# A change to a kernel

A Trainium2 kernel in raw Bass. Each change is traced through the code before it is run; then its result is given, and at the end why.

## The inputs

From the reference program:

~~~python
kernel_name = 'mk_macaron_d1_jaxref_r8_bf0d4b'
_drawn_inputs = setup_inputs
def setup_inputs(seed: int=0):
    np.random.seed(seed)
    _w = jnp.asarray
    def _L0_attn_setup():
        import jax, jax.numpy as jnp
        import numpy as np
        DIM = 128
        HEADS = 16
        HEAD_DIM = 64
        WINDOW = 64
        key = jax.random.key(seed)
        ks = jax.random.split(key, 9)
        s = lambda fan_in: 1.0 / np.sqrt(fan_in)
        x = jax.random.normal(ks[0], (2, 256, DIM), dtype=jnp.float32)
        W1 = jax.random.uniform(ks[1], (DIM, DIM), jnp.float32, -s(DIM), s(DIM))
        b1 = jax.random.uniform(ks[2], (DIM,), jnp.float32, -s(DIM), s(DIM))
        W2 = jax.random.uniform(ks[3], (DIM, DIM), jnp.float32, -s(DIM), s(DIM))
        b2 = jax.random.uniform(ks[4], (DIM,), jnp.float32, -s(DIM), s(DIM))
        Wg = jax.random.uniform(ks[5], (3 * HEADS * HEAD_DIM, DIM), jnp.float32, -s(DIM), s(DIM))
        bg = jax.random.uniform(ks[6], (3 * HEADS * HEAD_DIM,), jnp.float32, -s(DIM), s(DIM))
        Wo = jax.random.uniform(ks[7], (DIM, HEADS * HEAD_DIM), jnp.float32, -s(HEADS * HEAD_DIM), s(HEADS * HEAD_DIM))
        bo = jax.random.uniform(ks[8], (DIM,), jnp.float32, -s(HEADS * HEAD_DIM), s(HEADS * HEAD_DIM))
        return {'x': x, 'W1': W1, 'b1': b1, 'W2': W2, 'b2': b2, 'Wg': Wg, 'bg': bg, 'Wo': Wo, 'bo': bo}
    _L0_attn_in = _L0_attn_setup()
    def _L0_ffn_setup():
        import jax, jax.numpy as jnp
        import numpy as np
        DIM = 128
        HIDDEN = 384
        SCALE = 1.0 / 127.0
        def _dequant(w_int, dtype):
            return w_int.astype(dtype) * jnp.asarray(SCALE, dtype)
        key = jax.random.key(seed)
        k_x, k_g, k_u, k_d = jax.random.split(key, 4)
        x = jax.random.normal(k_x, (4, 256, DIM), dtype=jnp.float32)
        w_gate = jax.random.randint(k_g, (HIDDEN, DIM), -127, 128, dtype=jnp.int32)
        w_up = jax.random.randint(k_u, (HIDDEN, DIM), -127, 128, dtype=jnp.int32)
        w_down = jax.random.randint(k_d, (DIM, HIDDEN), -127, 128, dtype=jnp.int32)
        return {'x': x, 'w_gate': w_gate, 'w_up': w_up, 'w_down': w_down}
    _L0_ffn_in = _L0_ffn_setup()
    _d = {'L0_attn_x': _L0_attn_in['x'], 'L0_attn_W1': _L0_attn_in['W1'], 'L0_attn_b1': _L0_attn_in['b1'], 'L0_attn_W2': _L0_attn_in['W2'], 'L0_attn_b2': _L0_attn_in['b2'], 'L0_attn_Wg': _L0_attn_in['Wg'], 'L0_attn_bg': _L0_attn_in['bg'], 'L0_attn_Wo': _L0_attn_in['Wo'], 'L0_attn_bo': _L0_attn_in['bo'], 'L0_ffn_w_gate': _L0_ffn_in['w_gate'], 'L0_ffn_w_up': _L0_ffn_in['w_up'], 'L0_ffn_w_down': _L0_ffn_in['w_down']}
    _x0 = _d['L0_attn_x']
    _d['L0_attn_x'] = jax.random.normal(jax.random.fold_in(jax.random.key(seed), 1), (4, 1024, 128), dtype=_x0.dtype)
    del _x0
    return _d
def setup_inputs(seed=0):
    import zlib
    import numpy as np
    out = dict(_drawn_inputs(seed))
    spreads = {}
    factors = {'L0_attn_W1': 8.0,
     'L0_attn_b1': 8.0,
     'L0_attn_W2': 8.0,
     'L0_attn_b2': 8.0,
     'L0_attn_Wg': 8.0,
     'L0_attn_bg': 8.0,
     'L0_attn_Wo': 8.0,
     'L0_attn_bo': 8.0}
    for name, (base, spread) in spreads.items():
        noise = np.random.default_rng([zlib.crc32(name.encode()), seed]).standard_normal(out[name].shape)
        drawn = base * np.exp(spread * noise) if base else spread * noise
        out[name] = jnp.asarray(drawn.astype(out[name].dtype))
    for name, factor in factors.items():
        out[name] = (out[name] * factor).astype(out[name].dtype)
    return out
~~~

## The kernel

This version passes the check below. Parts that the changes do not touch are left out, as marked.

~~~python
from contextlib import ExitStack
import concourse.bass as bass
from concourse import mybir
F32 = mybir.dt.float32
F32R = mybir.dt.float32r
BF16 = mybir.dt.bfloat16
I32 = mybir.dt.int32
ALU = mybir.AluOpType
ACT = mybir.ActivationFunctionType
AX = mybir.AxisListType
P = 128
BANK = 512
MASKED = -3.0e38
EPS = 1e-5
class Tally:
    def __init__(self, sem, events, step=1):
        self.sem, self.events, self.step = sem, list(events), step
        self.per_pass = len(self.events) * step
    def after(self, event, turn):
        return (turn + 1) * self.per_pass + (self.events.index(event) + 1) * self.step
    def before(self, event, turn):
        return turn * self.per_pass + (self.events.index(event) + 1) * self.step
def macaron(nc, x, w1t, b1, w2t, b2, wqkvt, bqk, bv, wot, bo, wgatet, wupt, wdownt, out):
    TOK, D = x.shape
    BATCH, N = 4, TOK // 4
    DH, WINDOW = 64, 64
    PAIRS = wot.shape[0] // P
    TURNS = BATCH * PAIRS
    HID = wgatet.shape[1]
    HB = HID // P
    FS = 1.0 / 127.0
    CH = 512
    CHUNKS = TOK // CH
    CT = CH // P
    assert D == P and N == 1024 and CH == BANK
    STEPS = N // P
# ... lines 37 to 42 left out
    T_LAG, PV_LAG = 3, 5
    HEADS = "AB"
    SCORE = (0, 2)
    TRANSPOSED = (4, 5)
    ATTEND = 6
    MISC = 7
    ATTEND_AT = {5: 0, 7: 1, 1: 2, 3: 3}
    OUTPUTS = {6: "o0", 0: "o1", 2: "o2", 4: "o3"}
    JOBS = {1: "v0", 2: "k0", 3: "v1", 4: "k1", 5: "q0", 6: "q1"}
    FIRST = {"k0": 4, "k1": 5, "q0": 6, "q1": 3}
    JOB_ORDER = list(JOBS.values())
    T_BANK = {"ln1": 1, "ln2": 7}
    DOWN = 0
    WORK = 7
    hidden_keys = [(q * P + WINDOW, w) for q, w in zip(at_step, width)]
    EARLY = [lo >= BANK for lo, _ in hidden_keys]
    with ExitStack() as ctx:
        def sb(name, shape, dt=F32):
            return ctx.enter_context(nc.sbuf_tensor(name, shape, dt))
        def sem(name):
            return ctx.enter_context(nc.semaphore(name))
# ... lines 64 to 69 left out
        bqk_sb = sb("bqk_sb", [P, PAIRS, 2])
        bv_sb = sb("bv_sb", [P, PAIRS])
# ... lines 72 to 77 left out
        xres = sb("xres", [P, TOK // P * D])
# ... lines 79 to 87 left out
        wq_sb = probs[3][:].rearrange("p h n -> p (h n)")[:, 0:PAIRS * P]
# ... lines 89 to 96 left out
        LNS = ["ln1", "ln2"]
        xn = {"ln1": [sb(f"xn_ln1{k}", [P, CT, D]) for k in range(2)], "ln2": [sb("xn_ln2", [P, CT, D])]}
        stats = {ln: [sb(f"stats_{ln}{k}", [P, CT, 6]) for k in range(2)] for ln in LNS}
        mv = {ln: [sb(f"mv_{ln}{k}", [P, CT, 2]) for k in range(3)] for ln in LNS}
        rstd = {ln: [sb(f"rstd_{ln}{k}", [P, CT]) for k in range(3)] for ln in LNS}
# ... lines 102 to 105 left out
        wk_raw = vs[1][:].rearrange("p k d -> p (k d)")
        w_parts = (kt[1], kt[0])
        h_parts = qt[1]
        h_dram = nc.dram_tensor("h_split", [P, 2, TOK], F32, kind="Internal").ap()
        w_dram = nc.dram_tensor("w_split", [P, 2, 2, PAIRS * P], F32, kind="Internal").ap()
# ... lines 111 to 115 left out
        bvx = vs[0]
        banks = ctx.enter_context(nc.psum_tensor("banks", [P, 8, BANK], F32))
        ints_loaded = sem("ints_loaded")
        x_loaded = [sem(f"x_loaded{k}") for k in range(3)]
        loaded = sem("loaded")
# ... lines 121 to 124 left out
        bq_scaled = sem("bq_scaled")
        bvx_ready = sem("bvx_ready")
# ... lines 127 to 130 left out
        w_high = sem("w_high")
        w_low = sem("w_low")
        w_stored = sem("w_stored")
# ... lines 134 to 137 left out
        def phase(name, lns):
            t = Phase()
            T = lambda n, ev, step=1: Tally(sem(f"{name}_{n}"), ev, step)
# ... lines 141 to 159 left out
        pa, pd = phase("a", LNS), phase("d", LNS[:1])
        T = lambda n, ev, step=1: Tally(sem(n), ev, step)
# ... lines 162 to 170 left out
        def taker(c, g):
            return int(g == 2) if c % 2 else g % 2
# ... lines 173 to 198 left out
        def done(eng, tally, event, t):
            if t >= 0:
                eng.wait_ge(tally.sem, tally.after(event, t))
        def chunk(t):
            return slice(t * CH, (t + 1) * CH)
        def give_credits(eng, name):
            for t in credits[name]:
                eng.sem_inc(t.sem, t.per_pass)
        def half(h):
            return slice(DH * h, DH * h + DH)
        def back(i, c, lag):
            return (i, c - lag) if c >= lag else (i - 1, c - lag + STEPS)
        def two_back(i, c):
            p = c // 2
            return (p - 2, i) if p >= 2 else (p + 2, i - 1)
        def last_pair(i, p):
            return (p - 1, i) if p else (STEPS // 2 - 1, i - 1)
        def job_turn(job, i):
            return i + 1 if job[0] in "kq" else i - 1 if job in ("o1", "o2", "o3") else i
        def runs(job, carry, more):
            return more if job[0] in "kq" else carry or job not in ("o1", "o2", "o3")
        block = ctx.enter_context(nc.Block())
        @block.sync
        def _(sp):
# ... lines 223 to 227 left out
            for dst, src in ((iload[:, 0:HID], wgatet), (iload[:, HID:2 * HID], wupt),
                             (iload[:, 2 * HID:3 * HID].rearrange("p (j n) -> p j n", j=HB), wdownt.rearrange("(j p) n -> p j n", p=P))):
                sp.dma_start(dst, src).then_inc(ints_loaded, 16)
            for k in (1, 2):
                sp.dma_start(resident[:, x_parts[k], :], x_src[:, x_parts[k], :]).then_inc(x_loaded[k], 16)
            for dst, src in (
                (w1_sb[:], w1t), (w2_sb[:], w2t), (b1_sb[:], b1), (b2_sb[:], b2),
                (bqk_sb[:], bqk.rearrange("p (g t) -> p g t", t=2)), (bv_sb[:], bv),
                (wo_sb[:], wot.rearrange("(g p) n -> p g n", p=P)), (bo_row[:], bo), (wq_sb, wqkvt[:, 0:PAIRS * P]), (wk_raw, wqkvt[:, PAIRS * P:2 * PAIRS * P]),
            ):
                sp.dma_start(dst, src).then_inc(loaded, 16)
            w_src = wqkvt.rearrange("p (t g n) -> p t g n", t=3, n=P)
            def load_slots(n, r):
                h_at = sp.snap((n // PAIRS) * N) if not isinstance(n, int) else 0
                g_at = sp.snap(n % PAIRS) if not isinstance(n, int) else n
                if not isinstance(n, int):
                    sp.wait_ge(proj_v.sem, proj_v.after("v1", n - 2))
                    sp.wait_ge(qk_done.sem, qk_done.after("q1", n - 2))
                if not (isinstance(n, int) and n == 0):
                    sp.wait_ge(slots.sem, slots.after("b", n - 1))
                sp.dma_start(hslot[r][:], h_sb[:, bass.ds(h_at, N)]).then_inc(slots.sem, 16)
                sp.dma_start(wslot[r][:, 2 - 2 * r, :].unsqueeze(1), w_src[:, 2, bass.ds(g_at, 1), :]).then_inc(slots.sem, 16)
                sp.dma_start(bslot[r][:].unsqueeze(1), bqk_sb[:, bass.ds(g_at, 1), :]).then_inc(slots.sem, 16)
            def store_rows(t):
                sp.wait_ge(pa.h_low.sem, pa.h_low.after("h", t))
                for k in range(2):
                    sp.dma_start(h_dram[:, k, chunk(t)], h_parts[k][:, t % 2 * CH:(t % 2 + 1) * CH].bitcast(F32)).then_inc(h_stored[t % 2], 16)
            def load_parts(n):
                h_at = sp.snap((n // PAIRS) * N) if not isinstance(n, int) else 0
                g_at = sp.snap((n % PAIRS) * P) if not isinstance(n, int) else n * P
                if not isinstance(n, int):
                    sp.wait_ge(proj_qk.sem, proj_qk.after("q1", n - 1))
                    sp.wait_ge(parts.sem, parts.after("w", n - 2))
                for k in range(2):
                    sp.dma_start(hsplit[k].bitcast(F32), h_dram[:, k, bass.ds(h_at, N)]).then_inc(parts.sem, 16)
                sp.dma_start(wsplit[:].bitcast(F32), w_dram[:, :, :, bass.ds(g_at, P)]).then_inc(parts.sem, 16)
            sp.wait_ge(bq_scaled, 2)
            for j, src in enumerate((wq_sb, wk_raw)):
                sp.dma_start(wslot[0][:, j, :], src[:, 0:P]).then_inc(first_slot, 16)
            for j in range(2):
                sp.wait_ge(w_low, j + 1)
                for k in range(2):
                    sp.dma_start(w_dram[:, j, k, :], w_parts[j][k][:].bitcast(F32)).then_inc(w_stored, 16)
            store_rows(0)
            store_rows(1)
            sp.wait_ge(pa.h.sem, pa.h.after("h", N // CH - 1))
            load_slots(0, 0)
            load_slots(1, 1)
            for t in range(2, CHUNKS - 2):
                store_rows(t)
            sp.wait_ge(pa.gu.sem, pa.gu.after(f"u{HB - 1}", CHUNKS - 1))
            sp.wait_ge(w_stored, 16 * 4)
            for k in range(2):
                sp.wait_ge(h_stored[k], 16 * (CHUNKS - 2))
            load_parts(1)
            for t in range(CHUNKS - 2, CHUNKS):
                store_rows(t)
            for k in range(2):
                sp.wait_ge(h_stored[k], 16 * CHUNKS)
            def value_halves(n, r):
                sp.wait_ge(v_done.sem, v_done.after("v1", n))
                sp.wait_ge(attended.sem, attended.after(STEPS // 2 - 1, n - 1))
                for h in range(2):
                    sp.dma_start(vh[half(h), :, half(h)], vs[r][0:DH, 1:STEPS, half(h)]).then_inc(halves.sem, 16)
            sp.wait_ge(zeroed, 1)
            sp.wait_ge(pa.h.sem, pa.h.after("h", CHUNKS - 1))
# ... lines 294 to 301 left out
            with sp.Fori(0, CHUNKS) as t:
                at = sp.snap(t * CT)
                sp.wait_ge(pd.x1.sem, pd.x1.after("x", t))
                sp.dma_start(out_dst[:, bass.ds(at, CT), :], resident[:, bass.ds(at, CT), :]).then_inc(stored, 16)
            sp.wait_ge(stored, 16 * CHUNKS)
        @block.gpsimd
        def _(pool):
# ... lines 309 to 318 left out
            def rstd_of(ph, ln, t):
                done(pool, ph.stat[ln], f"a{CT - 1}", t)
                done(pool, ph.norm[ln], "n3", t - 3)
                pool.sem_inc(idle, 1)
                nc.gpsimd.tensor_scalar(veps[ln][:], mv[ln][t % 3][:, :, 1], EPS, None, ALU.add).then_inc(ph.rstd[ln].sem, 1)
                done(pool, ph.rstd[ln], "e", t)
                nc.gpsimd.tensor_tensor(rstd[ln][t % 3][:], veps[ln][:], mhalf[:], ALU.pow).then_inc(ph.rstd[ln].sem, 1)
            def layernorm(ph, t):
                done(pool, ph.rstd["ln1"], "r", t)
                done(pool, ph.tr["ln1"], "t", t - 2)
                pool.sem_inc(idle, 1)
                for k in range(CT):
                    nc.gpsimd.tensor_scalar(xn["ln1"][t % 2][:, k, :], xres[:, t * CH + k * D:t * CH + (k + 1) * D], mv["ln1"][t % 3][:, k, 0:1],
                                            rstd["ln1"][t % 3][:, k:k + 1], ALU.subtract, ALU.mult).then_inc(ph.norm["ln1"].sem, 1)
            def add_bias(t):
                if t == 0:
                    pool.wait_ge(bo_done, 2)
                done(pool, pa.norm["ln2"], "n3", t)
                here = xres[:, chunk(t)].rearrange("p (k d) -> p k d", d=D)
                nc.gpsimd.tensor_tensor(here, here, bo_all[:].unsqueeze(1).to_broadcast([P, CT, P]), ALU.add).then_inc(pa.biased.sem, 1)
            def feed_forward(ph):
                for t in range(3):
                    rstd_of(ph, "ln1", t)
                    if t < 2:
                        layernorm(ph, t)
                if ph is pa:
                    nc.gpsimd.memset(vh[:], 0.0).then_inc(zeroed, 1)
                for t in range(CHUNKS + 2):
                    if ph is pa and 0 <= t - 2 < CHUNKS:
                        rstd_of(pa, "ln2", t - 2)
                    if t + 2 < CHUNKS:
                        layernorm(ph, t + 2)
                    if ph is pa and 0 <= t - 2 < CHUNKS:
                        add_bias(t - 2)
                    if t + 3 < CHUNKS:
                        rstd_of(ph, "ln1", t + 3)
            feed_forward(pa)
            def normalise(c, i):
                pool.wait_ge(inverted.sem, inverted.after(c, i))
                pool.sem_inc(idle, 1)
                for h in range(2):
                    here = probs[c][:, h, 0:fulls[c] * P]
                    last = nc.gpsimd.tensor_scalar(here, here, recips[:, c, h:h + 1], None, ALU.mult)
                    if shared[c]:
                        last = nc.gpsimd.tensor_scalar(ends[c][:, half(h)], probs[c][:, h, fulls[c] * P:width[c]], recips[:, c, h:h + 1], None, ALU.mult)
                    last.then_inc(normed.sem, 1)
            with pool.Fori(0, TURNS) as i:
                for c in range(STEPS):
                    normalise(c, i)
            feed_forward(pd)
        @block.scalar
        def _(act):
            give_credits(act, "scalar")
            def queries_keys(name, n, r, bank=MISC):
                kind, j = name[0], int(name[1])
                act.wait_ge(proj_qk.sem, proj_qk.after(name, n))
                nc.scalar.activation((qt if kind == "q" else kt)[r][0][:, j * BANK:(j + 1) * BANK], banks[:, bank, :], ACT.Identity,
                                     bias=bslot[r][:, 0:1] if kind == "q" else bslot[r][:, 1:2]).then_inc(qk_high.sem, 1)
            def copy_transposed(ph, ln, t):
                done(act, ph.tr[ln], "t", t)
                if ln == "ln1":
                    done(act, ph.gu, f"u{HB - 1}", t - 2)
                    nc.scalar.activation(xth[t % 2][:, 0, :], banks[:, T_BANK[ln], :], ACT.Copy).then_inc(ph.copied[ln].sem, 1)
                else:
                    done(act, ph.m1, "m", t - 1)
                    nc.scalar.activation(x2t[:], banks[:, T_BANK[ln], :], ACT.Copy).then_inc(ph.copied[ln].sem, 1)
            def silus(ph, t):
                for j in range(HB):
                    done(act, ph.gu, f"g{j}", t)
                    done(act, ph.hid, f"h{j}", t - 1)
                    nc.scalar.activation(gated[:, j, :], banks[:, 1 + j, :], ACT.Silu, scale=FS).then_inc(ph.silu.sem, 1)
            def inner(t):
                done(act, pa.m1, "m", t)
                done(act, pa.m2, "m", t - 1)
                nc.scalar.activation(y1[:], banks[:, T_BANK["ln2"], :], ACT.Silu, bias=b1_sb[:]).then_inc(pa.y1.sem, 1)
            def hidden_state(t):
                done(act, pa.m2, "m", t)
                nc.scalar.activation(h_sb[:, chunk(t)], banks[:, T_BANK["ln2"], :], ACT.Identity, bias=b2_sb[:]).then_inc(pa.h.sem, 1)
                act.wait_ge(pa.h.sem, pa.h.after("h", t))
                if t >= 2:
                    act.wait_ge(h_stored[t % 2], 16 * 2 * (t // 2))
                nc.scalar.activation(h_parts[0][:, t % 2 * CH:(t % 2 + 1) * CH], h_sb[:, chunk(t)], ACT.Copy).then_inc(pa.h_high.sem, 1)
            def weight_parts():
                act.wait_ge(bq_scaled, 2)
                act.wait_ge(loaded, 16 * 10)
                for j, src in enumerate((wq_sb, wk_raw)):
                    nc.scalar.activation(w_parts[j][0][:], src, ACT.Copy).then_inc(w_high, 1)
            def feed_forward(ph):
                if ph is pa:
                    copy_transposed(ph, "ln1", 0)
                for t in range(CHUNKS + 3):
                    if t < CHUNKS:
                        silus(ph, t)
                    if ph is pa and t == 0:
                        act.wait_ge(bo_done, 1)
                        nc.scalar.activation(bo_all[:], banks[:, WORK, 0:P], ACT.Copy).then_inc(bo_done, 1)
                    if ph is pa and t == 1:
                        weight_parts()
                    if ph is pa and 0 <= t - 3 < CHUNKS:
                        hidden_state(t - 3)
                    if t + 1 < CHUNKS:
                        copy_transposed(ph, "ln1", t + 1)
                    if ph is pa and 0 <= t - 2 < CHUNKS:
                        if t - 2 == CHUNKS - 1:
                            queries_keys("q0", 0, 0, FIRST["q0"])
                        copy_transposed(pa, "ln2", t - 2)
                        if t - 2 == CHUNKS - 2:
                            act.wait_ge(w_stored, 16 * 4)
                            queries_keys("k0", 0, 0, FIRST["k0"])
                        if t - 2 == CHUNKS - 1:
                            queries_keys("q1", 0, 0, FIRST["q1"])
                        inner(t - 2)
                        if t - 2 == CHUNKS - 2:
                            queries_keys("k1", 0, 0, FIRST["k1"])
                        if t - 2 == CHUNKS - 1:
                            act.wait_ge(pa.y1.sem, pa.y1.after("y", t - 2))
                            nc.scalar.activation(spare[:], b1_sb[:], ACT.Exp, scale=0.0).then_inc(table, 1)
            feed_forward(pa)
            def exps(c, i):
                act.wait_ge(turned.sem, turned.after((c, groups[c] - 1), i - 1))
                for h in range(2):
                    act.wait_ge(maxed.sem, maxed.after(f"{c}{HEADS[h]}", i))
                    src = banks[:, SCORE[h]:SCORE[h] + 2, :].rearrange("p b n -> p (b n)")[:, 0:width[c]]
                    nc.scalar.activation(probs[c][:, h, :], src, ACT.Exp, bias=negmax[:, c, h:h + 1],
                                         accum_out=sums[:, c, h:h + 1]).then_inc(exped.sem, 1)
            def take(c, g, i):
                act.wait_ge(turned.sem, turned.after((c, g), i))
                act.wait_ge(attended.sem, attended.after(*two_back(i, c)))
                w = min(4, turns_in[c] - 4 * g)
                nc.scalar.activation(probst[c // 2 % 2][:, 4 * g:4 * g + w, c % 2 * P:(c % 2 + 1) * P],
                                     banks[:, TRANSPOSED[g % 2], 0:w * P].rearrange("p (t q) -> p t q", q=P), ACT.Copy).then_inc(taken[0].sem, 1)
            def attention_out(p, i):
                act.wait_ge(attended.sem, attended.after(p, i))
                act.wait_ge(wo_done.sem, wo_done.after(f"o{p}", i - 1))
                nc.scalar.activation(attn[:, p, :], banks[:, ATTEND, 0:2 * P], ACT.Copy).then_inc(attn_out.sem, 1)
            def step(c, i, r, carry=True, more=True):
                ti, tc = back(i, c, T_LAG)
                turning = carry or c >= T_LAG
                mine = [g for g in range(groups[tc]) if turning and taker(tc, g) == 0]
                for g in mine:
                    if g < 2:
                        take(tc, g, ti)
                exps(c, i)
                if c in ATTEND_AT and (carry or c >= PV_LAG):
                    for g in mine:
                        if g >= 2:
                            take(tc, g, ti)
                    attention_out(ATTEND_AT[c], i if c >= PV_LAG else i - 1)
                job = JOBS.get(c, "none")
                if job[0] in "kq" and runs(job, carry, more):
                    queries_keys(job, job_turn(job, i), 1 - r if job_turn(job, 0) else r)
                if c not in ATTEND_AT or not (carry or c >= PV_LAG):
                    for g in mine:
                        if g >= 2:
                            take(tc, g, ti)
            for c in range(STEPS):
                if c == 1:
                    for k in range(2):
                        act.wait_ge(h_stored[k], 16 * CHUNKS)
                step(c, 0, 0, carry=False)
            with act.Fori(0, TURNS // 2 - 1) as i2:
                for c in range(STEPS):
                    step(c, i2 * 2 + 1, 1)
                for c in range(STEPS):
                    step(c, i2 * 2 + 2, 0)
            for c in range(STEPS):
                step(c, TURNS - 1, 1, more=False)
            for c in range(PV_LAG):
                if c < T_LAG:
# ... lines 488 to 490 left out
                if c == 2:
                    copy_transposed(pd, "ln1", 0)
                if c in ATTEND_AT:
                    attention_out(ATTEND_AT[c], TURNS - 1)
            feed_forward(pd)
        @block.vector
        def _(dve):
            give_credits(dve, "vector")
            nc.vector.memset(ones_row[:], 1.0).then_inc(consts, 1)
            nc.vector.memset(bvx[:], 1.0).then_inc(consts, 1)
            dve.wait_ge(consts, 2)
            def statistics(ph, ln, t):
                done(dve, ph.norm[ln], "n3", t - 3)
                if ln == "ln2":
                    done(dve, ph.x1, "x", t)
                for k in range(CT):
                    nc.vector.bn_stats(stats[ln][t % 2][:, k, :], xres[:, t * CH + k * D:t * CH + (k + 1) * D]).then_inc(ph.stat[ln].sem, 1)
                done(dve, ph.stat[ln], f"s{CT - 1}", t)
                for k in range(CT):
                    nc.vector.bn_aggr(mv[ln][t % 3][:, k, :], stats[ln][t % 2][:, k, :]).then_inc(ph.stat[ln].sem, 1)
            def layernorm2(t):
                done(dve, pa.tr["ln2"], "t", t - 1)
                done(dve, pa.rstd["ln2"], "r", t)
                for k in range(CT):
                    last = nc.vector.tensor_scalar(xn["ln2"][0][:, k, :], xres[:, t * CH + k * D:t * CH + (k + 1) * D], mv["ln2"][t % 3][:, k, 0:1],
                                                   rstd["ln2"][t % 3][:, k:k + 1], ALU.subtract, ALU.mult)
                last.then_inc(pa.norm["ln2"].sem, 1)
            def low(ph, t):
                done(dve, ph.copied["ln1"], "c", t)
                done(dve, ph.gu, f"u{HB - 1}", t - 2)
                nc.vector.tensor_tensor(xth[t % 2][:, 1, :], banks[:, T_BANK["ln1"], :], xth[t % 2][:, 0, :], ALU.subtract).then_inc(ph.xlo.sem, 1)
            def gate(ph, t):
                for j in range(HB):
                    done(dve, ph.silu, f"g{j}", t)
                    done(dve, ph.gu, f"u{j}", t)
                    done(dve, ph.down, "d", t - 2)
                    nc.vector.tensor_tensor(hidden[t % 2][:, j, :], gated[:, j, :], banks[:, 1 + HB + j, :], ALU.mult).then_inc(ph.hid.sem, 1)
            def residual(ph, t):
                done(dve, ph.down, "d", t)
                here = xres[:, chunk(t)]
                nc.vector.scalar_tensor_tensor(out=here, in0=banks[:, DOWN, :], scalar=0.5 * FS * FS, in1=here,
                                               op0=ALU.mult, op1=ALU.add).then_inc(ph.x1.sem, 1)
            def weight_rests():
                for j, src in enumerate((wq_sb, wk_raw)):
                    dve.wait_ge(w_high, j + 1)
                    nc.vector.tensor_tensor(w_parts[j][1][:], src, w_parts[j][0][:], ALU.subtract).then_inc(w_low, 1)
            def row_rests(t):
                done(dve, pa.h_high, "h", t)
                if t >= 2:
                    dve.wait_ge(h_stored[t % 2], 16 * 2 * (t // 2))
                cols = slice(t % 2 * CH, (t % 2 + 1) * CH)
                nc.vector.tensor_tensor(h_parts[1][:, cols], h_sb[:, chunk(t)], h_parts[0][:, cols], ALU.subtract).then_inc(pa.h_low.sem, 1)
            def queries_keys_low(name, n, r, bank=MISC):
                kind, j = name[0], int(name[1])
                dve.wait_ge(qk_high.sem, qk_high.after(name, n))
                high, low = (t[:, j * BANK:(j + 1) * BANK] for t in (qt if kind == "q" else kt)[r])
                nc.vector.scalar_tensor_tensor(out=low, in0=banks[:, bank, :], scalar=bslot[r][:, 0:1] if kind == "q" else bslot[r][:, 1:2],
                                               in1=high, op0=ALU.add, op1=ALU.subtract).then_inc(qk_done.sem, 1)
            def feed_forward(ph):
                if ph is pa:
                    for t in range(3):
                        dve.wait_ge(x_loaded[t], 16)
                        statistics(ph, "ln1", t)
                        if t == 0:
                            dve.wait_ge(ints_loaded, 16 * 3)
                            nc.vector.tensor_copy(wff[:], iload[:, 0:2 * HID].rearrange("p (j n) -> p j n", n=P)).then_inc(weights_ready, 1)
                            nc.vector.tensor_copy(wdn[:], iload[:, 2 * HID:3 * HID].rearrange("p (j n) -> p j n", n=P)).then_inc(weights_ready, 1)
                if ph is pa:
                    low(ph, 0)
                    dve.wait_ge(loaded, 16 * 10)
                    for g in range(PAIRS):
                        nc.vector.tensor_scalar(bvx[:, g, :], bvx[:, g, :], bv_sb[:, g:g + 1], None, ALU.mult).then_inc(bvx_ready, 1)
                    nc.vector.tensor_scalar(bqk_sb[:, :, 0], bqk_sb[:, :, 0], DH ** -0.5, None, ALU.mult).then_inc(bq_scaled, 1)
                    nc.vector.tensor_scalar(wq_sb, wq_sb, DH ** -0.5, None, ALU.mult).then_inc(bq_scaled, 1)
                for t in range(CHUNKS + 2):
                    if t < CHUNKS:
                        gate(ph, t)
                    if ph is pa and 0 <= t - 2 < CHUNKS:
                        layernorm2(t - 2)
                    if t + 1 < CHUNKS:
                        low(ph, t + 1)
                    if t + 3 < CHUNKS:
                        statistics(ph, "ln1", t + 3)
                    if 0 <= t - 1 < CHUNKS:
                        residual(ph, t - 1)
                        if ph is pa:
                            statistics(pa, "ln2", t - 1)
                        if ph is pa and t == 2:
                            weight_rests()
                        if ph is pa and 3 <= t <= CHUNKS:
                            row_rests(t - 3)
                        if ph is pa and t == CHUNKS:
                            queries_keys_low("k0", 0, 0, FIRST["k0"])
                            queries_keys_low("k1", 0, 0, FIRST["k1"])
            feed_forward(pa)
            def row_max(c, i):
                lo, hi = hidden_keys[c]
                rows = banks[:, SCORE[0]:SCORE[0] + 4, :].rearrange("p (h b) n -> p h (b n)", h=2)
                dve.wait_ge(scored.sem, scored.after(f"{c}m" if EARLY[c] else f"{c}B", i))
                for heads in ([slice(0, 2)] if lo < BANK < hi else [slice(0, 1), slice(1, 2)]):
                    here = rows[:, heads, lo:hi]
                    hidden = mask[:, 0:hi - lo].unsqueeze(1).to_broadcast([P, here.shape[1], hi - lo])
                    last = nc.vector.tensor_tensor(here, here, hidden, ALU.add)
                last.then_inc(masked.sem, 1)
                dve.wait_ge(masked.sem, masked.after(c, i))
                for h in range(2):
                    dve.wait_ge(scored.sem, scored.after(f"{c}{HEADS[h]}", i))
                    nc.vector.tensor_reduce(negmax[:, c, h:h + 1], rows[:, h, 0:hi], AX.X, ALU.max, negate=True).then_inc(maxed.sem, 1)
            def invert(c, i):
                dve.wait_ge(exped.sem, exped.after(f"{c}B", i))
                nc.vector.reciprocal(recips[:, c, :], sums[:, c, :]).then_inc(inverted.sem, 1)
            def take(c, g, i):
                dve.wait_ge(turned.sem, turned.after((c, g), i))
                dve.wait_ge(attended.sem, attended.after(*two_back(i, c)))
                w = min(4, turns_in[c] - 4 * g)
                nc.vector.tensor_copy(probst[c // 2 % 2][:, 4 * g:4 * g + w, c % 2 * P:(c % 2 + 1) * P],
                                      banks[:, TRANSPOSED[g % 2], 0:w * P].rearrange("p (t q) -> p t q", q=P)).then_inc(taken[1].sem, 1)
            def values(name, n, r):
                j = int(name[1])
                dve.wait_ge(proj_v.sem, proj_v.after(name, n))
                nc.vector.tensor_copy(vs[r][:, 4 * j:4 * j + 4, :].rearrange("p m d -> p (m d)"), banks[:, MISC, :]).then_inc(v_done.sem, 1)
            def add_output(name, i):
                j = int(name[1])
                first, second = at_step[2 * j:2 * j + 2]
                at = (i // PAIRS) * STEPS + first
                at = at if isinstance(at, int) else dve.snap(at)
                dve.wait_ge(wo_done.sem, wo_done.after(name, i))
                dve.wait_ge(wo_added.sem, wo_added.after(name, i - 1))
                here = xres[:].rearrange("p (k d) -> p k d", d=P)[:, bass.ds(at, 2, step=second - first), :]
                nc.vector.tensor_tensor(here, banks[:, ATTEND, 2 * P:4 * P].rearrange("p (k d) -> p k d", d=P), here, ALU.add).then_inc(wo_added.sem, 1)
            def evict(job, i, r, carry, more):
                if not runs(job, carry, more):
                    return
                if job[0] == "o":
                    if not carry:
                        done(dve, pa.biased, "b", CHUNKS - 1)
                    add_output(job, job_turn(job, i))
                elif job[0] == "v":
                    values(job, i, r)
                else:
                    queries_keys_low(job, job_turn(job, i), 1 - r if job_turn(job, 0) else r)
            def step(c, i, r, carry=True, more=True):
                ti, tc = back(i, c, T_LAG)
                turning = carry or c >= T_LAG
                row_max(c, i)
                for g in range(groups[tc]):
                    if turning and taker(tc, g) == 1:
                        take(tc, g, ti)
                job = JOBS.get(c, "none")
                if job[0] == "v":
                    evict(job, i, r, carry, more)
                invert(c, i)
                if c in OUTPUTS:
                    evict(OUTPUTS[c], i, r, carry, more)
                if job[0] in "kq":
                    evict(job, i, r, carry, more)
            queries_keys_low("q0", 0, 0, FIRST["q0"])
            queries_keys_low("q1", 0, 0, FIRST["q1"])
            for c in range(STEPS):
                if c == 1:
                    for t in range(CHUNKS - 2, CHUNKS):
                        row_rests(t)
                step(c, 0, 0, carry=False)
            with dve.Fori(0, TURNS // 2 - 1) as i2:
                for c in range(STEPS):
                    step(c, i2 * 2 + 1, 1)
                for c in range(STEPS):
                    step(c, i2 * 2 + 2, 0)
            for c in range(STEPS):
                step(c, TURNS - 1, 1, more=False)
            for t in range(3):
                statistics(pd, "ln1", t)
            for c in range(PV_LAG):
                if c < T_LAG:
                    for g in range(groups[c + STEPS - T_LAG]):
                        if taker(c + STEPS - T_LAG, g) == 1:
                            take(c + STEPS - T_LAG, g, TURNS - 1)
                if c == 3:
                    low(pd, 0)
                if c in OUTPUTS:
                    add_output(OUTPUTS[c], TURNS - 1)
            dve.wait_ge(wo_added.sem, wo_added.after("o3", TURNS - 1))
            feed_forward(pd)
        @block.tensor
        def _(pe):
            give_credits(pe, "tensor")
            mm = nc.tensor.matmul
            def transposed(ph, ln, t):
                if ln == "ln1":
                    done(pe, ph.norm[ln], "n3", t)
                    done(pe, ph.silu, "g0", t - 1)
                    src = xn[ln][t % 2]
                else:
                    done(pe, ph.norm[ln], "n3", t)
                    done(pe, pa.h, "h", t - 1)
                    src = xn[ln][0]
                for k in range(CT):
                    last = nc.tensor.transpose(banks[:, T_BANK[ln], k * P:(k + 1) * P], src[:, k, :], ident[:])
                last.then_inc(ph.tr[ln].sem, 1)
            def gate_up(ph, t):
                done(pe, ph.xlo, "l", t)
                for j in range(2 * HB):
                    if j < HB:
                        done(pe, ph.silu, f"g{j}", t - 1)
                    else:
                        done(pe, ph.hid, f"h{j - HB}", t - 1)
                    if ph is pd and t == 0 and 1 + j == ATTEND:
                        pe.wait_ge(wo_added.sem, wo_added.after("o3", TURNS - 1))
                    mm(banks[:, 1 + j, :], wff[:, j, :], xth[t % 2][:, 0, :], start=True, stop=False)
                    mm(banks[:, 1 + j, :], wff[:, j, :], xth[t % 2][:, 1, :], start=False, stop=True).then_inc(ph.gu.sem, 1)
            def down(ph, t):
                done(pe, ph.hid, f"h{HB - 1}", t)
                done(pe, ph.x1, "x", t - 1)
                for k in range(CT):
                    for j in range(HB):
                        last = mm(banks[:, DOWN, k * P:(k + 1) * P], hidden[t % 2][:, j, k * P:(k + 1) * P], wdn[:, j, :],
                                  start=(j == 0), stop=(j == HB - 1))
                    if k == 1 and ph is pa and 0 <= t - 1 < CHUNKS:
                        transposed(pa, "ln2", t - 1)
                last.then_inc(ph.down.sem, 1)
            def inner(t):
                done(pe, pa.copied["ln2"], "c", t)
                mm(banks[:, T_BANK["ln2"], :], w1_sb[:], x2t[:], start=True, stop=True).then_inc(pa.m1.sem, 1)
            def outer(t):
                done(pe, pa.y1, "y", t)
                mm(banks[:, T_BANK["ln2"], :], w2_sb[:], y1[:], start=True, stop=True).then_inc(pa.m2.sem, 1)
            def project(name, n, r, bank=MISC):
# ... lines 718 to 728 left out
                if kind == "v":
                    for m in range(4):
                        toks = slice((4 * j + m) * P, (4 * j + m + 1) * P)
                        last = mm(bank[:, m * P:(m + 1) * P], hslot[r][:, toks], wslot[r][:, 2 - 2 * r, :], start=True, stop=True)
                elif whole:
                    last = mm(bank, wslot[0][:, "qk".index(kind), :], hslot[r][:, j * BANK:(j + 1) * BANK], start=True, stop=True)
                else:
                    for t, (sw, sh) in enumerate(((0, 0), (0, 1), (1, 0))):
                        last = mm(bank, wsplit[:, "qk".index(kind), sw, :], hsplit[sh][:, j * BANK:(j + 1) * BANK], start=t == 0, stop=t == 2)
                last.then_inc((proj_v if kind == "v" else proj_qk).sem, 1)
            def feed_forward(ph):
                if ph is pa:
                    transposed(ph, "ln1", 0)
                    pe.wait_ge(weights_ready, 2)
                for t in range(CHUNKS + 3):
                    if t < CHUNKS:
                        gate_up(ph, t)
                    if ph is pa and t == 0:
                        pe.wait_ge(loaded, 16 * 10)
                        pe.wait_ge(consts, 2)
                        pe.wait_ge(bvx_ready, PAIRS)
                        for g in range(PAIRS):
                            mm(banks[:, WORK, 0:P], bvx[:, g, :], wo_sb[:, g, :], start=(g == 0), stop=False)
                        mm(banks[:, WORK, 0:P], ones_row[:], bo_row[:], start=False, stop=True).then_inc(bo_done, 1)
                    if ph is pa and t == 2:
                        pe.wait_ge(bo_done, 2)
                    if ph is pa and 0 <= t - 3 < CHUNKS:
                        outer(t - 3)
                    if t + 1 < CHUNKS:
                        transposed(ph, "ln1", t + 1)
                    if 0 <= t - 1 < CHUNKS:
                        down(ph, t - 1)
                        if ph is pa and t == CHUNKS:
                            project("k0", 0, 0, FIRST["k0"])
                    elif ph is pa and 0 <= t - 2 < CHUNKS:
                        project("q0", 0, 0, FIRST["q0"])
                        transposed(pa, "ln2", t - 2)
                        project("q1", 0, 0, FIRST["q1"])
                    if ph is pa and 0 <= t - 2 < CHUNKS:
                        inner(t - 2)
                    if ph is pa and t == CHUNKS:
                        project("k1", 0, 0, FIRST["k1"])
            pe.wait_ge(gp_const, 5)
            feed_forward(pa)
            def misc_read(job, n):
                if job[0] in "kq":
                    pe.wait_ge(qk_done.sem, qk_done.after(job, n))
                else:
                    pe.wait_ge(v_done.sem, v_done.after(job, n))
            def output(name, i):
                j = int(name[1])
                g_at = (i % PAIRS) * P
                g_at = g_at if isinstance(g_at, int) else pe.snap(g_at)
                pe.wait_ge(attn_out.sem, attn_out.after(j, i))
                w = wo_sb[:].rearrange("p g n -> p (g n)")[:, bass.ds(g_at, P)]
                for b in range(2):
                    last = mm(banks[:, ATTEND, (2 + b) * P:(3 + b) * P], attn[:, j, b * P:(b + 1) * P], w, start=True, stop=True)
                last.then_inc(wo_done.sem, 1)
# ... lines 787 to 843 left out
            def turns_of(c, i, gs):
                for g in gs:
                    if g < groups[c]:
                        turn(c, g, i)
            def step(c, i, r, carry=True, more=True):
                ti, tc = back(i, c, T_LAG)
                turning = carry or c >= T_LAG
                attending = c in ATTEND_AT and (carry or c >= PV_LAG)
                score(c, i, r)
                if turning:
                    turns_of(tc, ti, (0, 1))
                job = JOBS.get(c, "none")
                if c in JOBS and runs(job, carry, more):
                    k = JOB_ORDER.index(job)
                    earlier = [name for name in JOB_ORDER[:k] if runs(name, carry, more)]
                    name, t = (earlier[-1], i) if earlier else (JOB_ORDER[-1], i - 1)
                    misc_read(name, job_turn(name, t))
                    if not carry and k == 0:
                        done(pe, pa.h, "h", CHUNKS - 1)
                    project(job, job_turn(job, i), 1 - r if job_turn(job, 0) else r)
                if turning and attending:
                    turns_of(tc, ti, (2, 3))
                if attending:
                    attend(ATTEND_AT[c], *((i, r) if c >= PV_LAG else (i - 1, 1 - r)))
                if c in OUTPUTS and runs(OUTPUTS[c], carry, more):
                    output(OUTPUTS[c], job_turn(OUTPUTS[c], i))
                if turning and not attending:
                    turns_of(tc, ti, (2, 3))
# ... lines 872 to 892 left out
def kernel(L0_attn_x, L0_attn_W1, L0_attn_b1, L0_attn_W2, L0_attn_b2, L0_attn_Wg, L0_attn_bg, L0_attn_Wo, L0_attn_bo,
# ... lines 894 to 910 left out
    for name, a in arrays.items():
        feed[f"in_{name}"] = np.ascontiguousarray(a)
        args.append(nc.dram_tensor(f"in_{name}", a.shape, mybir.dt.from_np(a.dtype), kind="ExternalInput").ap())
    out = nc.dram_tensor("y", arrays["x"].shape, F32, kind="ExternalOutput").ap()
# ... lines 915 to 918 left out
~~~

## The check

Each version is built for the chip and then run in the instruction-level simulator with its race detector on. The run must end, and the outputs must be finite and agree with the reference within bounds. A version can fail by a data race, a semaphore race, a deadlock, NaN or inf, wrong values, a read of memory that it has not written, or a refusal by the build. The simulator fills memory that was never written with NaN and refuses most reads of bytes that still belong to an earlier tile.

## Change 1, to the kernel above

~~~diff
--- before.py
+++ after.py
@@ -264,10 +264,6 @@
             sp.wait_ge(bq_scaled, 2)
             for j, src in enumerate((wq_sb, wk_raw)):
                 sp.dma_start(wslot[0][:, j, :], src[:, 0:P]).then_inc(first_slot, 16)
-            for j in range(2):
-                sp.wait_ge(w_low, j + 1)
-                for k in range(2):
-                    sp.dma_start(w_dram[:, j, k, :], w_parts[j][k][:].bitcast(F32)).then_inc(w_stored, 16)
             store_rows(0)
             store_rows(1)
             sp.wait_ge(pa.h.sem, pa.h.after("h", N // CH - 1))
@@ -275,6 +271,11 @@
             load_slots(1, 1)
             for t in range(2, CHUNKS - 2):
                 store_rows(t)
+                if t == 4:
+                    for j in range(2):
+                        sp.wait_ge(w_low, 2 * j + 2)
+                        for k in range(2):
+                            sp.dma_start(w_dram[:, j, k, :], w_parts[j][k][:].bitcast(F32)).then_inc(w_stored, 16)
             sp.wait_ge(pa.gu.sem, pa.gu.after(f"u{HB - 1}", CHUNKS - 1))
             sp.wait_ge(w_stored, 16 * 4)
             for k in range(2):
@@ -339,7 +340,7 @@
             def feed_forward(ph):
                 for t in range(3):
                     rstd_of(ph, "ln1", t)
-                    if t < 2:
+                    if t == 1 or (t == 0 and ph is pd):
                         layernorm(ph, t)
                 if ph is pa:
                     nc.gpsimd.memset(vh[:], 0.0).then_inc(zeroed, 1)
@@ -398,22 +399,22 @@
                 if t >= 2:
                     act.wait_ge(h_stored[t % 2], 16 * 2 * (t // 2))
                 nc.scalar.activation(h_parts[0][:, t % 2 * CH:(t % 2 + 1) * CH], h_sb[:, chunk(t)], ACT.Copy).then_inc(pa.h_high.sem, 1)
-            def weight_parts():
+            def weight_parts(k):
                 act.wait_ge(bq_scaled, 2)
                 act.wait_ge(loaded, 16 * 10)
-                for j, src in enumerate((wq_sb, wk_raw)):
-                    nc.scalar.activation(w_parts[j][0][:], src, ACT.Copy).then_inc(w_high, 1)
+                j, cols = k // 2, slice(k % 2 * BANK, (k % 2 + 1) * BANK)
+                nc.scalar.activation(w_parts[j][0][:, cols], (wq_sb, wk_raw)[j][:, cols], ACT.Copy).then_inc(w_high, 1)
             def feed_forward(ph):
                 if ph is pa:
                     copy_transposed(ph, "ln1", 0)
                 for t in range(CHUNKS + 3):
                     if t < CHUNKS:
                         silus(ph, t)
-                    if ph is pa and t == 0:
+                    if ph is pa and t == 1:
                         act.wait_ge(bo_done, 1)
                         nc.scalar.activation(bo_all[:], banks[:, WORK, 0:P], ACT.Copy).then_inc(bo_done, 1)
-                    if ph is pa and t == 1:
-                        weight_parts()
+                    if ph is pa and 2 <= t < 6:
+                        weight_parts(t - 2)
                     if ph is pa and 0 <= t - 3 < CHUNKS:
                         hidden_state(t - 3)
                     if t + 1 < CHUNKS:
@@ -515,6 +516,11 @@
                     last = nc.vector.tensor_scalar(xn["ln2"][0][:, k, :], xres[:, t * CH + k * D:t * CH + (k + 1) * D], mv["ln2"][t % 3][:, k, 0:1],
                                                    rstd["ln2"][t % 3][:, k:k + 1], ALU.subtract, ALU.mult)
                 last.then_inc(pa.norm["ln2"].sem, 1)
+            def first_layernorm():
+                done(dve, pa.rstd["ln1"], "r", 0)
+                for k in range(CT):
+                    nc.vector.tensor_scalar(xn["ln1"][0][:, k, :], xres[:, k * D:(k + 1) * D], mv["ln1"][0][:, k, 0:1],
+                                            rstd["ln1"][0][:, k:k + 1], ALU.subtract, ALU.mult).then_inc(pa.norm["ln1"].sem, 1)
             def low(ph, t):
                 done(dve, ph.copied["ln1"], "c", t)
                 done(dve, ph.gu, f"u{HB - 1}", t - 2)
@@ -530,10 +536,10 @@
                 here = xres[:, chunk(t)]
                 nc.vector.scalar_tensor_tensor(out=here, in0=banks[:, DOWN, :], scalar=0.5 * FS * FS, in1=here,
                                                op0=ALU.mult, op1=ALU.add).then_inc(ph.x1.sem, 1)
-            def weight_rests():
-                for j, src in enumerate((wq_sb, wk_raw)):
-                    dve.wait_ge(w_high, j + 1)
-                    nc.vector.tensor_tensor(w_parts[j][1][:], src, w_parts[j][0][:], ALU.subtract).then_inc(w_low, 1)
+            def weight_rests(k):
+                dve.wait_ge(w_high, k + 1)
+                j, cols = k // 2, slice(k % 2 * BANK, (k % 2 + 1) * BANK)
+                nc.vector.tensor_tensor(w_parts[j][1][:, cols], (wq_sb, wk_raw)[j][:, cols], w_parts[j][0][:, cols], ALU.subtract).then_inc(w_low, 1)
             def row_rests(t):
                 done(dve, pa.h_high, "h", t)
                 if t >= 2:
@@ -551,17 +557,13 @@
                     for t in range(3):
                         dve.wait_ge(x_loaded[t], 16)
                         statistics(ph, "ln1", t)
+                        if t == 1:
+                            low(ph, 0)
                         if t == 0:
+                            first_layernorm()
                             dve.wait_ge(ints_loaded, 16 * 3)
                             nc.vector.tensor_copy(wff[:], iload[:, 0:2 * HID].rearrange("p (j n) -> p j n", n=P)).then_inc(weights_ready, 1)
                             nc.vector.tensor_copy(wdn[:], iload[:, 2 * HID:3 * HID].rearrange("p (j n) -> p j n", n=P)).then_inc(weights_ready, 1)
-                if ph is pa:
-                    low(ph, 0)
-                    dve.wait_ge(loaded, 16 * 10)
-                    for g in range(PAIRS):
-                        nc.vector.tensor_scalar(bvx[:, g, :], bvx[:, g, :], bv_sb[:, g:g + 1], None, ALU.mult).then_inc(bvx_ready, 1)
-                    nc.vector.tensor_scalar(bqk_sb[:, :, 0], bqk_sb[:, :, 0], DH ** -0.5, None, ALU.mult).then_inc(bq_scaled, 1)
-                    nc.vector.tensor_scalar(wq_sb, wq_sb, DH ** -0.5, None, ALU.mult).then_inc(bq_scaled, 1)
                 for t in range(CHUNKS + 2):
                     if t < CHUNKS:
                         gate(ph, t)
@@ -571,12 +573,18 @@
                         low(ph, t + 1)
                     if t + 3 < CHUNKS:
                         statistics(ph, "ln1", t + 3)
+                    if ph is pa and t == 0:
+                        dve.wait_ge(loaded, 16 * 10)
+                        for g in range(PAIRS):
+                            nc.vector.tensor_scalar(bvx[:, g, :], bvx[:, g, :], bv_sb[:, g:g + 1], None, ALU.mult).then_inc(bvx_ready, 1)
+                        nc.vector.tensor_scalar(bqk_sb[:, :, 0], bqk_sb[:, :, 0], DH ** -0.5, None, ALU.mult).then_inc(bq_scaled, 1)
+                        nc.vector.tensor_scalar(wq_sb, wq_sb, DH ** -0.5, None, ALU.mult).then_inc(bq_scaled, 1)
                     if 0 <= t - 1 < CHUNKS:
                         residual(ph, t - 1)
                         if ph is pa:
                             statistics(pa, "ln2", t - 1)
-                        if ph is pa and t == 2:
-                            weight_rests()
+                        if ph is pa and 3 <= t < 7:
+                            weight_rests(t - 3)
                         if ph is pa and 3 <= t <= CHUNKS:
                             row_rests(t - 3)
                         if ph is pa and t == CHUNKS:
@@ -647,10 +655,9 @@
             queries_keys_low("q0", 0, 0, FIRST["q0"])
             queries_keys_low("q1", 0, 0, FIRST["q1"])
             for c in range(STEPS):
-                if c == 1:
-                    for t in range(CHUNKS - 2, CHUNKS):
-                        row_rests(t)
                 step(c, 0, 0, carry=False)
+                if c in (0, 1):
+                    row_rests(CHUNKS - 2 + c)
             with dve.Fori(0, TURNS // 2 - 1) as i2:
                 for c in range(STEPS):
                     step(c, i2 * 2 + 1, 1)
@@ -743,7 +750,7 @@
                 for t in range(CHUNKS + 3):
                     if t < CHUNKS:
                         gate_up(ph, t)
-                    if ph is pa and t == 0:
+                    if ph is pa and t == 1:
                         pe.wait_ge(loaded, 16 * 10)
                         pe.wait_ge(consts, 2)
                         pe.wait_ge(bvx_ready, PAIRS)
~~~

### Trace

1. The hunks, in order.
 - SP: four `w_dram` stores move from before `store_rows(0)` to after `store_rows(4)`, waiting `w_low` 2 and 4 (was 1 and 2).
 - Pool: `layernorm(pa, 0)` is dropped and kept for `pd`.
 - ACT: `weight_parts(k)` covers 512-column halves at t = 2..5; the `bo_all` copy moves from t = 0 to t = 1.
 - DVE: new `first_layernorm` writes `xn["ln1"][0]` and increments `pa.norm["ln1"]`.
 - DVE: `weight_rests(k)` covers halves at t = 3..6.
 - DVE: `low(ph, 0)` moves between `statistics(1)` and `statistics(2)`; the `bvx`/`bqk_sb`/`wq_sb` scaling moves into loop t = 0.
 - DVE: `row_rests(6)` and `row_rests(7)`, both formerly before step 1, now follow steps 0 and 1.
 - PE: the bias matmuls into bank 7 (`WORK`) move from t = 0 to t = 1.

2. Sizes: TOK = 4 × 1024 = 4096, so CHUNKS = 8; PAIRS = 8, `PAIRS * P` = 1024, STEPS = 8, HB = 3, TURNS = 32.

3. Weight stores. Do the new counts cover both halves? `w_high` rises 1..4 on ACT at t = 2..5. DVE's `dve.wait_ge(w_high, k + 1)` precedes each subtraction, and `w_low` rises 1..4. With j = k // 2, `w_low` 2 means both halves of j = 0 and 4 means both of j = 1. Columns 0:512 and 512:1024 fill 1024. The high half is also finished, since each low half waited for it. SP reaches the stores after `store_rows(4)`, which needs DVE's t = 7, later than `weight_rests(3)` at t = 6. The reader-side wait `act.wait_ge(w_stored, 16 * 4)` before k0 comes at ACT t = 8, after `hidden_state(4)` at t = 7, so no cycle forms. That wait still protects `kt[0]`, which is `w_parts[1]`. `load_parts(1)` also waits 64.

4. Could the later SP stores starve `hidden_state`? `hidden_state(6)` needs `h_stored[0]` ≥ 96, from chunks 0, 2 and 4, stored before the weight stores. `hidden_state(7)` needs `h_stored[1]` ≥ 96, from chunks 1, 3 and 5; chunk 5 follows the weight stores, whose `w_low` 4 is due at DVE t = 6. Satisfied.

5. First layernorm. DVE waits `r,0`, which Pool reaches after `a3,0`; so `mv[0]` and `rstd[0]` are complete when read. Can Pool's `layernorm(1)` increments on the same semaphore arrive before DVE's four? Pool's `rstd_of(1)` waits `a3,1`, from `statistics(1)`, placed after `first_layernorm` on DVE; the Trainium skill's PSUM page calls the Vector queue strict FIFO. The statistics increment is therefore behind the four, and Pool follows it. `layernorm(2)` reuses slot 0 after `done(pool, ph.tr["ln1"], "t", 0)`. Operands are SBUF fp32 with `[P,1]` scalars, the same form as in `layernorm2`.

6. Removing Pool's `layernorm(0)` also removes its wait on `r,0`. Does `rstd_of(1)` overwrite `veps` while `pow` of chunk 0 reads it? Its `a3,1` wait lies behind DVE's own `r,0` wait, so `pow` has finished. The order survives through DVE.

7. `low(0)` before `statistics(2)`: it needs ACT `c,0` ← PE `t,0` ← norm `n3,0`, which DVE has already issued. None of these needs chunk 2's statistics, so DVE proceeds.

8. Bias matmuls. PE at t = 1 does `gate_up(1)`, then waits `bvx_ready` 8. DVE produces that at t = 0 after `gate(0)`, `low(1)` and `statistics(3)`; these need PE's `gate_up(0)` and `transposed(1)` and ACT's t = 0 copy, all earlier. Bank 7 is next written by `transposed(pa, "ln2", 0)`, inside `down(1)` at loop t = 2, after `pe.wait_ge(bo_done, 2)`. Gate and up use banks 1..6. Pool's `add_bias(0)` waits `bo_done` 2. In order.

9. `row_rests` in turn 0. DVE now runs `step(0)`, `row_rests(6)`, `step(1)`, `row_rests(7)`. Who needs chunk 7's low part early? ACT is untouched by the diff there: `if c == 1:` followed by `act.wait_ge(h_stored[k], 16 * CHUNKS)`, that is 128 on each semaphore, before `step(1, 0, 0, carry=False)`. Each `store_rows` adds 2 × 16 = 32 to `h_stored[t % 2]`. `h_stored[1]` gets 32 from each of chunks 1, 3, 5, 7, so 128 needs `store_rows(7)`; without it the value is 96. No other printed line increments it.

10. What does `store_rows(7)` need? `sp.wait_ge(pa.h_low.sem, pa.h_low.after("h", 7))`, whose eighth increment is `row_rests(7)` on DVE. That instruction now sits behind DVE `step(1)`.

11. Can DVE finish `step(1)` without ACT's step 1? Inside it, `row_max(1, 0)` needs PE scores, `values("v0")` needs the projection, then `invert(1, 0)` executes `dve.wait_ge(exped.sem, exped.after("1B", 0))`. Is that level reachable early? `after` is one `per_pass` of credit plus the position of "1B", and `exps` increments `exped` once per head. The event list is in a left-out part, but the name "1B" is the second head of c = 1, and its increment is issued by `exps(1, 0)`. Before its c = 1 wait ACT has issued only `exps(0, 0)`, two increments. The credit alone gives `per_pass`, and c = 0 adds two, short of "1B" with events in c order.

12. The cycle: ACT before `step(1)` waits `h_stored[1]` 128 ← SP `store_rows(7)` ← `pa.h_low` for chunk 7 ← DVE `row_rests(7)` ← DVE `invert(1, 0)` ← ACT `exps(1, 0)`, behind ACT's own wait. Before the change both calls preceded DVE's `step(1)`, so of the two inverts `row_rests(7)` depended only on `invert(0)`, satisfied by `exps(0)`. `row_rests(6)` after step 0 remains fine: chunk 6 completes and `h_stored[0]` reaches 128.

13. Can any engine slip past? A `wait_ge` holds all later instructions of its own stream, and both streams are straight-line here. PE and Pool cannot supply `h_low` or `exped`.

14. Weighing. Steps 3 to 8 show the moved weights, the first layernorm and the bias work closing on printed waits; aliases in left-out lines stay unseen. The circle of step 12 needs no particular timing and should stop ACT, DVE and SP in turn 0 on every schedule, before any output is stored. The forecast is a deadlock.

Verdict before the run: it deadlocks (chance of passing: 3 in 100).

### Result

The version deadlocked.

~~~text
DeadlockException: Deadlock detected!
simulate(): machine quiescent with 18 timeline(s) still parked — deadlock:
  Core 0: DVE waits for ACT, ACT waits for SP, SP waits for DVE.
  The program has branches, so an instruction said to be still to come may never run.
  Core 0: DVE is stuck at I-2033 (Reciprocal, kernel.py:609): exped (Sem165) is 18 and must be >= 20. ACT I-867 (Activation, kernel.py:443) would add 1, but comes 1 instruction after I-866, where ACT is stuck; 61 more instructions would add to it.
  Core 0: ACT is stuck at I-866 (EventSemaphore, just before kernel.py:443): h_stored1 (Sem119) is 96 and must be >= 128. SP I-117 (DMACopy, kernel.py:254) would add 16, but SP is stuck at it; 1 more instruction would add to it.
~~~

## Trying a fix

Step 12 found this circle: ACT parks with h_stored1 at 96 of 128, SP at chunk 7's store, and DVE at the Reciprocal with exped 18 of 20. ACT's c = 1 wait must follow exps(1, 0), yet precede q0's qt[1] overwrite at c = 5.

~~~diff
--- before.py
+++ after.py
@@ -474,5 +474,5 @@
                             take(tc, g, ti)
             for c in range(STEPS):
-                if c == 1:
+                if c == 2:
                     for k in range(2):
                         act.wait_ge(h_stored[k], 16 * CHUNKS)
~~~

ACT now issues exps(1, 0) first, so DVE can finish invert(1, 0) and row_rests(7), and SP can bring h_stored1 to 128. The wait still precedes ACT's q0 write to qt[1] at c = 5, and DVE's low write follows qk_high. Counts and space stay unchanged. A left-out alias touched by exps(1, 0), or a later fault hidden by the deadlock, is the remaining risk, judged small. Chance of passing: 91 in 100.

The patched version passed the check.

The run confirms that the circle is gone and that the check finds no race or wrong value; the patched version was not run on a chip. The patch cures the fault: the wait keeps its levels, stays ahead of the q0 job, and the change keeps all its hunks. It gives up nothing and adds no order. Calling `row_rests(7)` before DVE's `step(1)` again would open the circle as well, but would take back that part of the change. The moved hunks passed together, so none is proven alone.

## Why change 1 failed

The deciding rule comes from the code: each engine's stream is in order, so a wait that stands ahead of an instruction which its own producer needs can never be met. A chip would hang too; the Trainium skill's page on debugging hangs lists unsatisfiable waits as a cause. Before the change, both `row_rests` calls ran ahead of DVE's `step(1)`, and that alone made ACT's early wait safe.

The trace in hindsight. The forecast was right. Steps 9 to 12 decided it, and they hold. The message names no chunk and no `row_rests`; those two come from the code.

Step 11 rested on a left-out event list, "with events in c order". The message fits that reading: 18 is likely a credit of 16 plus two exps, and 20 is 16 plus 4.

The deadlocked run said nothing about races of the hunks in steps 3 to 8 with code past the point where it stopped. The patched version keeps those hunks and passes, so the check finds no fault in them together.

To carry over. When a producer call is moved behind a step on one engine, follow its semaphore through every relay to the engine that finally waits on it, and check that this wait does not stand ahead of something the step itself needs.
